# A change to a kernel

A Trainium2 kernel in raw Bass. Each change is traced through the code before it is run; then its result is given, and at the end why.

## The inputs

From the reference program:

~~~python
kernel_name = 'mk_seq_postln_d1_jaxref_r4_95c1f3'
~~~

The reference program's inputs, by name, type and shape:

~~~text
L0_attn_x: float32 [8, 1024, 256]
L0_attn_w_q: float32 [256, 256]
L0_attn_s_q: float32 []
L0_attn_b_q: float32 [256]
L0_attn_w_k: float32 [256, 256]
L0_attn_s_k: float32 []
L0_attn_b_k: float32 [256]
L0_attn_w_v: float32 [256, 256]
L0_attn_s_v: float32 []
L0_attn_b_v: float32 [256]
L0_attn_w_o: float32 [256, 256]
L0_attn_s_o: float32 []
L0_attn_b_o: float32 [256]
L0_ffn_w_gate: float32 [704, 256]
L0_ffn_w_up: float32 [704, 256]
L0_ffn_w_down: float32 [256, 704]
~~~

## The kernel

This version passes the check below. Parts that the changes do not touch are left out, as marked.

~~~python
import itertools
import math
from contextlib import ExitStack
from dataclasses import dataclass
from typing import Callable
import concourse.bass as bass
from concourse import mybir
F32 = mybir.dt.float32
F32R = mybir.dt.float32r
BF16 = mybir.dt.bfloat16
ALU = mybir.AluOpType
ACT = mybir.ActivationFunctionType
AX = mybir.AxisListType
P = 128
BANK = 512
NB, S, H = 8, 1024, 256
T = NB * S
NH, D = 16, 16
I = 704
BLK = 16
HC = H // P
GH = 4
NG = NH // GH
AV = 32
GP = GH // 2
HALF = P // 2
# ... lines 27 to 29 left out
DV = D + 1
NTILES = T // P
KR = SLOTS * D
KM = KR + 2
SCORE_ORDER = (1, 3, 0, 2)
ALONE_ORDER = (1, 0, 3, 2)
RING = 3
PR = 3
PAIRS = 3
LOADS = 16 * 4 * SLOTS
NGR = NB * NG
QH = S // BANK
SB = 16
MU = GH * (S // P)
AHEAD = 6
# ... lines 45 to 50 stand in the diff
FLAT = STEP * 4.0 / 3.0
NUDGE = 1.0 - 2.0 ** -22
PRODUCTS = ((0, 0), (0, 1), (1, 0))
PROJECTED = ((0, 0), (1, 0), (0, 1))
MIDS = ((0.25, 0.5), (0.75, 0.5), (1.25, 0.5), (1.75, 0.5), (2.5, 1.0), (3.5, 1.0), (5.0, 2.0))
# ... lines 56 to 62 left out
class At:
    def __init__(self, r, k, unroll):
        self.r, self.k, self.u = r, k, unroll
    def plus(self, d):
        return At(self.r, self.k + d, self.u)
    def lin(self, a, c=0):
        return a * self.k + c if self.r is None else self.r * (a * self.u) + (a * self.k + c)
    def slot(self, n):
        return self.k % n
    def turn(self, n, a, c=0):
        if self.r is None:
            return a * (self.k // n) + c
        return self.r * (a * (self.u // n)) + (a * (self.k // n) + c)
    def ok(self, n):
        return self.r is not None or 0 <= self.k < n
# ... lines 78 to 86 left out
def wait(eng, sem, n):
    if isinstance(n, int):
        if n > 0:
            eng.wait_ge(sem, n)
    else:
        assert n.min_val > 0
        eng.wait_ge(sem, n)
class Chain:
    def __init__(self, eng, sem, per_step, i):
        self.eng, self.sem, self.n, self.per, self.i = eng, sem, 0, per_step, i
# ... lines 97 to 104 left out
def max_column(u):
    half, pair, t = max_tile_at(u)
    return (half * GP + pair) * (S // P) + t
class MaximaOut:
# ... lines 109 to 113 left out
    def part(self, nc, pool, i):
# ... lines 115 to 120 left out
    def into_stack(self, sp, qs, i):
        sp.wait_ge(self.parted, i.lin(2, 2))
        for part in range(2):
            rows = qs[KR + part:P:HALF, i.slot(RING)].bitcast(F32).rearrange("a j (t b q) -> a (j t) b q", b=P // BQ,
# ... lines 125 to 128 left out
def build(nc, x, w_q, s_q, b_q, w_k, s_k, b_k, w_v, s_v, b_v, w_o, s_o, b_o, w_gate, w_up, w_down, out):
    x_tok = x.rearrange("b s h -> (b s) h")
    out_tok = out.rearrange("b s h -> (b s) h")
    qk_dram = nc.dram_tensor("qk_parts", [2, 2, NB, H, S], F32, kind="Internal").ap()
    ctx_dram = nc.dram_tensor("ctx_raw", [NG, P, T], F32, kind="Internal").ap()
    rden_dram = nc.dram_tensor("rden", [NH, T], F32, kind="Internal").ap()
    with ExitStack() as ctx:
        sb = lambda name, shape, dt=F32: ctx.enter_context(nc.sbuf_tensor(name, shape, dt))
        sem = lambda name: ctx.enter_context(nc.semaphore(name))
        local = lambda inner: lambda name, shape, dt=F32: inner.enter_context(nc.sbuf_tensor(name, shape, dt))
        ps = ctx.enter_context(nc.psum_tensor("ps", [P, 8, BANK], F32))
        ident = sb("ident", [P, P])
        wT = sb("wT", [P, 2, HC, H])
        s_all = sb("s_all", [P, 4])
        b_col = sb("b_col", [P, 2, HC])
        b_row = sb("b_row", [P, 2, H])
        amax_w = sb("amax_w", [P, 3, 8 * H // BLK])
        rcp_w = sb("rcp_w", [P, 3, 8 * H // BLK])
        numbers = sb("numbers", [P, 4])
        qs = sb("qs", [P, RING, GP, S], F32R)
        ks = sb("ks", [P, RING, GP, S], F32R)
        stack_in = [sem(f"stack_in{j}") for j in range(RING)]
        negmax = sb("negmax", [P, RING, MU])
        turned_rows = sb("turned_rows", [P, MU])
        mrow = sb("mrow", [P, 2, MU], F32R)
        craw = sb("craw", [P, QH, BANK])
# ... lines 155 to 160 stand in the diff
        c_in = [sem(f"c_in{j}") for j in range(PAIRS)]
        x_in = [sem(f"x3_in{j}") for j in range(PAIRS)]
        weights_in = [sem(f"weights_in{j}") for j in range(4)]
        qk_consts_in = [sem(f"qk_consts_in{j}") for j in range(2)]
        vo_consts_in = sem("vo_consts_in")
        ffn_w_in = [sem(f"ffn_w_in{j}") for j in range(3)]
        qk_float = sem("qk_float")
        v_ready = sem("v_ready")
        wt_ready = sem("wt_ready")
        wt_split = sem("wt_split")
        scales_done = sem("scales_done")
        with ExitStack() as inner:
            sbi = local(inner)
            vals = sbi("vals", [P, NTILES, NH, DV])
            first = project(nc, sbi, sem, x_tok, (w_q, w_k, w_v, w_o), (s_q, s_k, s_v, s_o), (b_q, b_k, b_v, b_o),
                            (w_gate, w_up, w_down), amax_w, rcp_w, scales_done, qk_dram, vals, ps, ident, wT, s_all, b_col, b_row, numbers, weights_in, qk_consts_in,
                            vo_consts_in, qs, ks, stack_in, negmax, maxima_out, qk_stored, qk_float,
                            v_ready)
        cin = sb("cin", [P, PAIRS, 2, HC, 2 * P])
        xin = sb("xin3", [P, PAIRS, 2, H])
        wguT = sb("wguT", [P, 2, HC, 2 * I], F32R)
# ... lines 182 to 221 stand in the diff
    NCH = T // C
    TJ = C // P
    MAX_FROM = S // C + 2
    MAX_PER = 4
    TURN = MAX_FROM + MU // MAX_PER
    LAST = NTILES - S // P
    MX, QK, VV = 2, 4, 6
    w_nat = (vals[:, LAST:].rearrange("p t h d -> p (t h d)")[:, 0:4 * HC * H]
             .rearrange("p (m c h) -> p m c h", m=4, c=HC))
    xh = qs[:, 2].rearrange("p j n -> p (j n)").rearrange("p (s c n) -> p s c n", s=2, c=HC)
    wqk = sb("wqk", [P, 2, 2, HC, H], F32R)
    xin = sb("xin", [P, 2, TJ, H])
# ... lines 234 to 237 left out
    stage = sb("stage", [P, 8 * H])
# ... lines 239 to 247 left out
    x_in = [sem(f"x_in{j}") for j in range(2)]
# ... lines 249 to 257 left out
    max_read = sem("max_read0")
# ... lines 259 to 276 left out
        return (At(None, k, 2) for k in range(NCH))
# ... lines 278 to 280 left out
    def sync(sp):
        def load_weights(m):
            sp.dma_start(w_nat[:, m], ws[m].rearrange("(c p) i -> p c i", p=P)).then_inc(weights_in[m], 16)
        load_weights(0)
        load_chunk(sp, At(None, 0, 2))
        load_weights(1)
        load_weights(2)
        load_chunk(sp, At(None, 1, 2))
        load_weights(3)
        def first_groups(i):
            for group, queries in ((0, MAX_FROM - 2), (1, TURN - 4)):
                if i.k == queries:
                    for n in range(S // C):
                        sp.wait_ge(qk_stored[n], 64)
                    load_stack(sp, At(None, group, RING), 0, qk_dram, qs, stack_in)
                if i.k == queries + 1:
                    sp.wait_ge(ones_ready, 2)
                    load_stack(sp, At(None, group, RING), 1, qk_dram, ks, stack_in)
        def stage_weights(job):
            if job is None:
                return
            wait(sp, scales_done, 3 * job)
            src = (ffn_ws[2].rearrange("(c p) i -> p c i", p=P) if job == 2
                   else ffn_ws[job].rearrange("(j p) h -> p j h", p=I // 8))
            dst = staged(job).rearrange("p (c i) -> p c i", c=src.shape[1])
            sp.dma_start(dst, src).then_inc(stage_in, 16)
        for i in chunks():
            stage_weights(scale_job(i))
            first_groups(i)
            if i.k == TURN:
                maxima_out.into_stack(sp, qs, At(None, 0, RING))
            for m in range(4):
                sp.wait_ge(qk_split, i.lin(4, m + 1))
                half = qk_dram[m // 2].rearrange("t b (c p) n -> b c p t n", p=P)
                half = half[bass.ds(i.turn(2, 1), 1), m % 2, :, :, i.slot(2) * C:(i.slot(2) + 1) * C]
                sp.dma_start(half.rearrange("b p t n -> (b p) t n"),
                             parts[:, i.slot(2), m].bitcast(F32)).then_inc(qk_stored[i.slot(2)], 16)
    def gpsimd(pool):
        nc.gpsimd.memset(ident[:, :], 0.0).then_inc(ident_zero, 1)
        pool.wait_ge(ident_zero, 1)
        nc.gpsimd.affine_select(out=ident[:, :], in_=ident[:, :], compare_op=ALU.not_equal, fill=1.0, base=0,
                                pattern=[[-1, P]], channel_multiplier=1).then_inc(ident_ready, 1)
        for m in range(2):
            pool.dma_start(s_all[:, m:m + 1], ss[m].partition_broadcast(P)).then_inc(qk_consts_in[m], 16)
            pool.dma_start(b_col[:, m], bs[m].rearrange("(c p) -> p c", p=P),
                           allow_slow_non_contiguous=True).then_inc(qk_consts_in[m], 16)
        for m in range(2, 4):
            pool.dma_start(s_all[:, m:m + 1], ss[m].partition_broadcast(P)).then_inc(vo_consts_in, 16)
            pool.dma_start(b_row[:, m - 2], bs[m].partition_broadcast(P)).then_inc(vo_consts_in, 16)
        pool.wait_ge(ident_ready, 1)
        nc.gpsimd.memset(vals[:, 0:LAST, :, D:DV], 1.0).then_inc(v_ones, 1)
        for n, value in enumerate((EPS, -0.5, 1e-12, FLAT)):
            nc.gpsimd.memset(numbers[:, n:n + 1], value).then_inc(numbers_ready, 1)
        pool.wait_ge(v_ones, 1)
        pool.wait_ge(numbers_ready, 4)
        for half in range(2):
            top = half * HALF
            nc.gpsimd.memset(ks[top + P // 4:top + HALF, :, :, :].bitcast(F32), 1.0).then_inc(ones_ready, 1)
        pool.wait_ge(ones_ready, 2)
        pool.wait_ge(wT_psum, 4)
        nc.gpsimd.memset(vals[:, LAST:, :, D:DV], 1.0).then_inc(v_ones, 1)
        maxima_out.part(nc, pool, At(None, 0, RING))
    def tensor(pe):
        def weights_by_input(m):
# ... lines 345 to 347 left out
            for c in range(HC):
                for o in range(HC):
                    last = nc.tensor.transpose(ps[:, w_bank(m), c * H + o * P:c * H + (o + 1) * P],
                                               w_nat[:, m, o, c * P:(c + 1) * P], ident[:, :])
            last.then_inc(wT_psum, 1)
        def transpose_x(i):
            pe.wait_ge(x_in[i.slot(2)], i.turn(2, 16, 16))
            wait(pe, xT_ready, i.lin(1))
            for c in range(HC):
                for j in range(TJ):
                    last = nc.tensor.transpose(ps[:, c, j * P:(j + 1) * P],
                                               xin[:, i.slot(2), j, c * P:(c + 1) * P], ident[:, :])
            last.then_inc(xT_psum, 1)
        def max_unit(i, k):
# ... lines 362 to 364 left out
            group, t, pair, bank = unit_at(u)
# ... lines 366 to 368 left out
            for half in range(2):
                rows = slice(half * HALF, half * HALF + KR)
                last = nc.tensor.matmul(ps[:, MX + half, :], qs[rows, group, pair, t * P:(t + 1) * P],
# ... lines 372 to 374 left out
        def queries_and_keys(i, m):
            wait(pe, qk_float, i.lin(4, m - 1))
            for n, (a, b) in enumerate(PROJECTED):
# ... lines 378 to 380 left out
                for c in range(HC):
                    last = nc.tensor.matmul(ps[:, QK + m % 2, :], wqk[:, a, m // 2, c, (m % 2) * P:(m % 2 + 1) * P],
# ... lines 383 to 469 left out
    def vector(dve):
        def take_max(i, k):
            u = units(i)[k]
            if u is not None:
                group, t, pair, bank = unit_at(u)
# ... lines 475 to 509 left out
        def values(i, n):
            dve.wait_ge(v_psum, i.lin(2, n + 1))
            for j in (2 * n, 2 * n + 1):
                last = nc.vector.scalar_tensor_tensor(
# ... lines 514 to 554 left out
def invert_sums(nc, dve, i, sums, craw_stored, rden_ready):
    for qh in range(QH):
        dve.wait_ge(craw_stored[qh], i.lin(32, 32))
    nc.vector.reciprocal(sums[:, :, :], sums[:, :, :]).then_inc(rden_ready, 1)
def store_rden(sp, i, rden_dram, sums, rden_ready, rden_stored):
    sp.wait_ge(rden_ready, i.lin(1, 1))
    n = i.lin(1)
    for qh in range(QH):
        dst = rden_dram[bass.ds((n % NG) * GH, GH), bass.ds((n // NG) * S + qh * BANK, BANK)]
        sp.dma_start(dst.rearrange("h (s n) -> h s n", s=SB), sums[:, qh]).then_inc(rden_stored, 16)
def load_context(sp, i, ctx_dram, rden_dram, cin, c_in):
# ... lines 566 to 568 left out
    for c in range(HC):
        sp.dma_start(cin[:, n, 0, c], raw[c, :, :, bass.ds(i.lin(P), 2 * P)]).then_inc(c_in[n], 16)
        sp.dma_start(cin[:, n, 1, c], rden[c, :, bass.ds(i.lin(P), 2 * P)].unsqueeze(1)
                     .to_broadcast([NH // HC, D, 2 * P])).then_inc(c_in[n], 16)
def load_x(sp, i, x_tok, xin, x_in):
    n = (i.k // 2) % PAIRS
    sp.dma_start(xin[:, n], x_tok[bass.ds(i.lin(P), 2 * P), :].rearrange("(j p) h -> p j h", p=P)
                 ).then_inc(x_in[n], 16)
def load_stack(eng, i, side, qk_dram, stack, stack_in):
    n = i.slot(RING)
    groups = qk_dram[side].rearrange("t b (g j a d) n -> t (b g) a d j n", d=D, a=2, j=GP)
    for j, part in enumerate((PARTS_Q, PARTS_K)[side]):
        for half in range(2):
            src = groups[part, bass.ds(i.lin(1), 1), half].rearrange("x d j n -> (x d) j n")
            at = half * HALF + j * D
            eng.dma_start(stack[at:at + D, n].bitcast(F32), src).then_inc(stack_in[n], 16)
def load_stacks(eng, i, qk_dram, qs, ks, stack_in):
    for side, stack in enumerate((qs, ks)):
# ... lines 587 to 593 stand in the diff
    MX, SC, PV = 0, 4, 7
    IC = (I + P - 1) // P
    WB = I // 8
    FQ_PER_GROUP = 8
    FQ_STEPS = 6 * (2 * len(MIDS) + 5)
# ... lines 599 to 627 stand in the diff
                yield g, u
    item = {which: n for n, which in enumerate(items())}
    def groups():
        return (At(None, k, RING) for k in range(-1, NGR))
    def maxima(i, s):
        if s < ST - AHEAD:
            return i.plus(1), 2 * (s + AHEAD)
        return i.plus(2), 2 * (s - (ST - AHEAD))
    def sync(sp):
        projections_done(sp)
        def store(i, qh):
            sp.wait_ge(craw_ready, i.lin(QH, qh + 1))
            n = i.lin(1)
            sp.dma_start(ctx_dram[bass.ds(n % NG, 1), :, bass.ds((n // NG) * S + qh * BANK, BANK)]
                         .rearrange("a p n -> (a p) n"), craw[:, qh]).then_inc(craw_stored[qh], 16)
            if qh == 0:
                wait(sp, rden_stored, i.lin(16 * QH))
            sp.dma_start(sums[:, qh], craw[D:P:AV, qh, :].rearrange("h (s n) -> h s n", s=SB)
                         ).then_inc(craw_stored[qh], 16)
        for i in groups():
            if i.ok(NGR - 2):
                wait(sp, pv_done, i.lin(ST))
                load_stacks(sp, i.plus(2), qk_dram, qs, ks, stack_in)
            if i.k == 0:
                for j in range(2):
                    sp.dma_start(wgu[:, j], ffn_ws[j].rearrange("(j p) h -> p j h", p=WB)).then_inc(ffn_w_in[j], 16)
                sp.dma_start(wd[:, :, :], ffn_ws[2].rearrange("(c p) i -> p c i", p=P)).then_inc(ffn_w_in[2], 16)
            if i.plus(-1).ok(NGR):
                store_rden(sp, i.plus(-1), rden_dram, sums, rden_ready, rden_stored)
            if i.ok(NGR):
                store(i, 0)
            if i.ok(NGR - 1):
                maxima_out.into_stack(sp, qs, i.plus(1))
            if i.k == NGR - 1:
                for qh in range(QH):
                    sp.wait_ge(craw_stored[qh], 32 * (NGR - 1))
                sp.wait_ge(rden_stored, 16 * QH * (NGR - 1))
                sp.wait_ge(pv_done, ST * (NGR - NG))
                for n in range(0, 2 * (PAIRS - 1), 2):
                    load_context(sp, At(None, n, 2), ctx_dram, rden_dram, cin, c_in)
                    load_x(sp, At(None, n, 2), x_tok, xin, x_in)
            if i.ok(NGR):
                store(i, 1)
    def tensor(pe):
        def max_due(i, u):
            if u == 0:
                pe.wait_ge(stack_in[i.slot(RING)], i.turn(RING, LOADS, LOADS))
            wait(pe, max_read, item[i.k, u] - 1)
        def max_bank(i, u, bank):
            half, pair, t = max_tile_at(u)
            rows = slice(half * HALF, half * HALF + KR)
            return nc.tensor.matmul(ps[:, MX + 2 * (item[i.k, u] % 2) + bank, :],
                                    qs[rows, i.slot(RING), pair, t * P:(t + 1) * P],
                                    ks[rows, i.slot(RING), pair, bank * BANK:(bank + 1) * BANK],
                                    start=True, stop=True)
        def score_tile(i, s, n):
# ... lines 684 to 697 stand in the diff
        def max_and_scores(j, u, ahead, first):
            if j is not None:
                max_due(j, u)
            for bank in range(QH):
                if j is not None:
                    last = max_bank(j, u, bank)
                    if bank == QH - 1:
                        last.then_inc(max_psum, 1)
                if ahead is not None:
                    score_tile(*ahead, first + bank)
        def values(i, s, half):
            qh, kt = divmod(s, KT)
            cols = slice(half * BANK // 2, (half + 1) * BANK // 2)
            if half == 0:
                pe.wait_ge(prob_ready, i.lin(ST * GH, (s + 1) * GH))
                if kt == 0:
                    wait(pe, craw_ready, i.lin(QH, qh))
                if i.k == 0 and s == 0:
                    pe.wait_ge(v_ready, 2 * (T // BANK))
            for h in range(GH):
                last = nc.tensor.matmul(ps[h * AV:h * AV + DV, PV, cols],
                                        vals[:, i.k // NG * KT + kt, i.k % NG * GH + h, :],
                                        prob[:, prob_slot(i, s), h, cols], start=kt == 0 and half == 0,
# ... lines 721 to 726 stand in the diff
                ahead = ahead if ahead[0].ok(NGR) else None
                j, u = maxima(i, s)
# ... lines 729 to 738 stand in the diff
                max_and_scores(j, u + 1, ahead, 2)
                if before[0].ok(NGR):
# ... lines 741 to 772 stand in the diff
            wait(act, craw_stored[qh], i.lin(32))
            nc.scalar.activation(craw[:, qh], ps[:, PV, :], ACT.Copy).then_inc(craw_ready, 1)
        for i in groups():
            for s in range(ST):
                j, t = (i.plus(1), 0) if s == ST - 1 else (i, s + 1)
                before, qh = (i, s // KT - 1) if s else (i.plus(-1), QH - 1)
                if j.ok(NGR):
                    exps(j, t, range(0, GH - 1))
                if s % KT == 0 and before.ok(NGR):
# ... lines 782 to 808 stand in the diff
                for u in (first, first + 1):
                    if j.ok(NGR):
                        bank = MX + 2 * (item[j.k, u] % 2)
                        dve.wait_ge(max_psum, j.lin(MU, u + 1 - MU - LEAD))
                        nc.vector.tensor_reduce(negmax[:, j.slot(RING), max_column(u):max_column(u) + 1],
                                                ps[:, bank:bank + 2, :], AX.XY, ALU.max,
                                                negate=True).then_inc(max_read, 1)
# ... lines 816 to 829 stand in the diff
        def link(ins):
            n[0] += 1
            ins.then_inc(fq_chain, 1)
            pool.wait_ge(fq_chain, n[0])
            if n[0] % FQ_PER_GROUP == 0:
                next_maxima()
        def next_maxima():
            maxima_out.part(nc, pool, At(None, group[0], RING))
# ... lines 838 to 840 left out
        pool.wait_ge(scales_done, 9)
        for job in range(3):
            pool.wait_ge(ffn_w_in[job], 16)
        for job, half in itertools.product(range(3), range(2)):
# ... lines 845 to 866 left out
def feed_buffers(sb):
    IC = (I + P - 1) // P
# ... lines 869 to 877 left out
    bend_of_h = sb("bend_of_h", [P, I])
    xm = sb("xm", [P, H], BF16)
    xqT = sb("xqT", [P, 2, HC, P], F32R)
    hs = sb("hs", [P, 2, 3, NBH])
    hm = sb("hm", [P, 2, I], BF16)
    hg = sb("hg", [P, I])
    hq = sb("hq", [P, I])
# ... lines 885 to 909 stand in the diff
    z = take(2, H)
    names = ("xb_ready ctxT_ready wo_psum wo_used mv1_ready rstd1_ready "
             "x1_ready xsum_ready xgrid_ready xq_ready xt_psum xqT_high xqT_ready xn_ready xm_ready xbend_ready hn_ready hm_ready hbend_ready gate_psum up_psum silu_ready h_made "
             "hsum_ready hgrid_ready hq_ready hT_psum hT_ready dn_psum z_used mv2_ready rstd2_ready fin_ready "
             "stats1_ready stats2_ready gx_chain gh_chain pow1_chain pow2_chain shift1_chain shift2_chain").split()
    sems = {name: sem(name) for name in names}
# ... lines 916 to 935 stand in the diff
            t = i.plus(-7)
            if t.ok(NT):
                due(sp, "fin_ready", t.lin(1, 1))
                sp.dma_start(out_tok[bass.ds(t.lin(P), P), :], fin[:, t.slot(2)]
# ... lines 940 to 946 stand in the diff
            for c in range(HC):
                last = nc.tensor.matmul(ps[:, WO, 0:H], ctxT[:, t.slot(2), c, :], wT[:, 1, c, :],
                                        start=c == 0, stop=c == HC - 1)
            last.then_inc(sems["wo_psum"], 1)
        def gate_and_up(t):
            due(pe, "xqT_ready", t.lin(1, 1))
            due(pe, "h_made", t.lin(1))
            for n0 in range(0, 2 * I, BANK):
                n1 = min(n0 + BANK, 2 * I)
                for n, (a, b) in enumerate(PRODUCTS):
                    for c in range(HC):
                        last = nc.tensor.matmul(ps[:, GU + n0 // BANK, 0:n1 - n0], xqT[:, a, c, :],
                                                wguT[:, b, c, n0:n1], start=n == 0 and c == 0,
                                                stop=n == len(PRODUCTS) - 1 and c == HC - 1)
                if n0 < I <= n1:
                    last.then_inc(sems["gate_psum"], 1)
            last.then_inc(sems["up_psum"], 1)
        def h_by_width(t):
            due(pe, "hq_ready", t.lin(1, 1))
            for c in range(IC):
                rows = min(P, I - c * P)
                last = nc.tensor.transpose(ps[0:rows, HT + c // 4, (c % 4) * P:(c % 4 + 1) * P],
                                           hq[:, c * P:c * P + rows], ident[:, :])
                if c in (3, IC - 1):
                    last.then_inc(sems["hT_psum"], 1)
        def down(t):
            due(pe, "z_used", t.lin(1))
            for c in range(IC):
                if c in (0, 4):
                    pe.wait_ge(sems["hT_ready"], t.lin(2, 1 + c // 4))
                rows = min(P, I - c * P)
                last = nc.tensor.matmul(ps[:, DN, 0:H], hT[0:rows, c, :], wdT[0:rows, c, :],
                                        start=c == 0, stop=c == IC - 1)
            last.then_inc(sems["dn_psum"], 1)
# ... lines 981 to 998 stand in the diff
            link(nc.scalar.activation(centre[:, n, 1:2], centre[:, n, 0:1], ACT.Copy, scale=rstd[:, n, 1:2]))
            link.close()
        def output(t):
            due(act, "rstd2_ready", t.lin(1, 1))
            shift(t, 1, "shift2_chain")
            wait(act, stored[t.slot(2)], t.turn(2, 16))
# ... lines 1005 to 1017 left out
        def copy_hT(t):
            act.wait_ge(sems["hT_psum"], t.lin(2, 1))
            due(act, "dn_psum", t.lin(1))
            nc.scalar.activation(hT[:, 0:4, :].rearrange("p c n -> p (c n)"), ps[:, HT, :],
                                 ACT.Copy).then_inc(sems["hT_ready"], 1)
            act.wait_ge(sems["hT_psum"], t.lin(2, 2))
            rows = I % P
            nc.scalar.activation(hT[:, 4, :], ps[:, HT + 1, 0:P], ACT.Copy)
            nc.scalar.activation(hT[0:rows, 5, :], ps[0:rows, HT + 1, P:2 * P],
                                 ACT.Copy).then_inc(sems["hT_ready"], 1)
        def bend_x(t):
# ... lines 1029 to 1033 left out
            nc.scalar.activation(xm[:, :], bend_of_x[:, :], ACT.Identity,
                                 bias=numbers[:, 3:4]).then_inc(sems["xm_ready"], 1)
        def bend_h(t):
# ... lines 1037 to 1042 left out
            nc.scalar.activation(hm[:, n], bend_of_h[:, :], ACT.Identity,
                                 bias=numbers[:, 3:4]).then_inc(sems["hm_ready"], 1)
        def copy_xqT(t):
            due(act, "xt_psum", t.lin(1, 1))
# ... lines 1047 to 1058 stand in the diff
                self.t, self.chain, self.src, self.blocks, self.norm, self.magic = (
                    t, sems[chain], src, blocks, norm, magic)
            def after(self, n):
# ... lines 1062 to 1074 left out
            def divide(self):
                self.after(3)
                n = self.blocks.shape[2]
                return nc.vector.scalar_tensor_tensor(
                    out=by(self.norm), in0=by(self.src), scalar=NUDGE,
                    in1=self.blocks[:, 2].unsqueeze(2).to_broadcast([P, n, BLK]), op0=ALU.mult,
                    op1=ALU.mult)
# ... lines 1082 to 1089 stand in the diff
            n4 = t4.slot(2)
            gh = Grid(t4, "gh_chain", h[:, :], hs[:, n4], hn[:, n4], hm[:, n4])
            if on4:
# ... lines 1093 to 1098 left out
            if on3:
                due(dve, "xqT_high", t3.lin(1, 1))
                nc.vector.tensor_tensor(xqT[:, 1].rearrange("p c n -> p (c n)"), ps[:, XT, 0:H],
                                        xqT[:, 0].rearrange("p c n -> p (c n)").bitcast(F32),
                                        ALU.subtract).then_inc(sems["xqT_ready"], 1)
# ... lines 1104 to 1130 left out
            if on2:
                due(dve, "xsum_ready", t2.lin(1, 1))
                nc.vector.tensor_tensor(xg[:, :], xn[:, :], xm[:, :],
                                        ALU.subtract).then_inc(sems["xgrid_ready"], 1)
# ... lines 1135 to 1144 left out
            if on3:
                due(dve, "silu_ready", t3.lin(1, 1))
                due(dve, "up_psum", t3.lin(1, 1))
                up = ps[:, GU:GU + 3, :].rearrange("p b n -> p (b n)")[:, I:2 * I]
                nc.vector.tensor_tensor(h[:, :], sg[:, :], up, ALU.mult).then_inc(sems["h_made"], 1)
            if on6:
# ... lines 1151 to 1164 stand in the diff
                pool.wait_ge(c_in[pair], i.turn(2 * PAIRS, 32 * HC, 32 * HC))
                due(pool, "wo_psum", i.lin(1, -1))
                raw, rcp = (cin[:, pair, part, :, half * P:(half + 1) * P] for part in range(2))
                nc.gpsimd.tensor_tensor(ctxT[:, n], raw, rcp,
                                        ALU.mult).then_inc(sems["ctxT_ready"], 1)
            if i.ok(NT):
                pool.wait_ge(x_in[pair], i.turn(2 * PAIRS, 16, 16))
                due(pool, "wo_used", i.lin(1, -1))
                nc.gpsimd.tensor_tensor(xb[:, i.slot(2)], xin[:, pair, half], b_row[:, 1],
# ... lines 1174 to 1188 left out
            if t.ok(NT):
                due(pool, "hsum_ready", t.lin(1, 1))
                nc.gpsimd.tensor_tensor(hg[:, :], hn[:, t.slot(2)], hm[:, t.slot(2)],
                                        ALU.subtract).then_inc(sems["hgrid_ready"], 1)
                due(pool, "hgrid_ready", t.lin(1, 1))
                wait(pool, sems["hT_psum"], t.lin(2))
# ... lines 1195 to 1223 left out
~~~

## The check

Each version is built for the chip and then run in the instruction-level simulator with its race detector on. The run must end, and the outputs must be finite and agree with the reference within bounds. A version can fail by a data race, a semaphore race, a deadlock, NaN or inf, wrong values, a read of memory that it has not written, or a refusal by the build. The simulator fills memory that was never written with NaN and refuses most reads of bytes that still belong to an earlier tile.

## Change 1, to the kernel above

~~~diff
--- before.py
+++ after.py
@@ -45,6 +45,8 @@
 LEAD = 2 * AHEAD
 BQ = 32
 ARRIVED = 16 * 2 * (P // BQ)
+FILL = 3
+TILES_RUN = NTILES + 7
 EPS = 1e-5
 STEP = 2.0 ** 22
 BEND = (STEP / 6.0) ** 0.5
@@ -155,6 +157,7 @@
         sums = sb("sums", [GH * SB, QH, BANK // SB])
         maxima_out = MaximaOut(turned_rows, mrow, sem("mrow_turned"), sem("mrow_parted"), sem("mrow_in"))
         qk_stored = [sem(f"qk_stored{j}") for j in range(2)]
+        craw_ready = sem("craw_ready")
         craw_stored = [sem(f"craw_stored{j}") for j in range(QH)]
         rden_ready = sem("rden_ready")
         rden_stored = sem("rden_stored")
@@ -182,40 +185,42 @@
         wdT = sb("wdT", [P, (I + P - 1) // P, H])
         buffers = feed_buffers(sb)
         room = sb("room", [P, PR * GH * BANK])
+        fq = sb("fq", [P, 3 * 4 * H])
+        third = feed(nc, sem, room, fq, buffers, x_tok, ctx_dram, rden_dram, out_tok, ps, ident, wT, s_all, b_row,
+                     wguT, wdT, wt_ready, wt_split, numbers, sums, craw_ready, craw_stored, rden_ready, rden_stored,
+                     cin, xin, c_in, x_in)
         with ExitStack() as inner:
             second = attend(nc, local(inner), sem, room, qk_dram, vals, ctx_dram, rden_dram, ps, ident,
-                            (w_gate, w_up, w_down), amax_w, rcp_w, scales_done, ffn_w_in, wguT, wdT, qs, ks, stack_in, negmax, maxima_out,
-                            qk_stored, qk_float, v_ready, wt_ready, wt_split, craw, sums, craw_stored,
-                            rden_ready, rden_stored, x_tok, cin, xin, c_in, x_in)
-        third = feed(nc, sb, sem, room, buffers, x_tok, ctx_dram, rden_dram, out_tok, ps, ident, wT, s_all, b_row,
-                     wguT, wdT, wt_ready, wt_split, numbers, sums, craw_stored, rden_ready, rden_stored, cin, xin,
-                     c_in, x_in)
+                            (w_gate, w_up, w_down), amax_w, rcp_w, scales_done, ffn_w_in, wguT, wdT, qs, ks, stack_in,
+                            negmax, maxima_out, qk_stored, qk_float, v_ready, wt_ready, wt_split, craw, sums,
+                            craw_ready, craw_stored, rden_ready, rden_stored, x_tok, cin, xin, c_in, x_in,
+                            [fq[:, j * 4 * H:(j + 1) * 4 * H] for j in range(3)], third)
         with nc.Block() as block:
             @block.sync
             def _(sp):
                 first.sync(sp)
                 second.sync(sp)
-                third.sync(sp)
+                third.sync(sp, range(TILES_RUN))
             @block.gpsimd
             def _(pool):
                 first.gpsimd(pool)
                 second.gpsimd(pool)
-                third.gpsimd(pool)
+                third.gpsimd(pool, range(TILES_RUN))
             @block.tensor
             def _(pe):
                 first.tensor(pe)
                 second.tensor(pe)
-                third.tensor(pe)
+                third.tensor(pe, range(FILL, TILES_RUN))
             @block.scalar
             def _(act):
                 first.scalar(act)
                 second.scalar(act)
-                third.scalar(act)
+                third.scalar(act, range(FILL, TILES_RUN))
             @block.vector
             def _(dve):
                 first.vector(dve)
                 second.vector(dve)
-                third.vector(dve)
+                third.vector(dve, range(FILL, TILES_RUN))
 def project(nc, sb, sem, x_tok, ws, ss, bs, ffn_ws, amax_w, rcp_w, scales_done, qk_dram, vals, ps, ident, wT, s_all, b_col, b_row, numbers, weights_in,
             qk_consts_in, vo_consts_in, qs, ks, stack_in, negmax, maxima_out, qk_stored, qk_float, v_ready):
     C = BANK
@@ -587,7 +592,7 @@
         load_stack(eng, i, side, qk_dram, stack, stack_in)
 def attend(nc, sb, sem, room, qk_dram, vals, ctx_dram, rden_dram, ps, ident, ffn_ws, amax_w, rcp_w,
            scales_done, ffn_w_in, wguT, wdT, qs, ks, stack_in, negmax, maxima_out, qk_stored, qk_float, v_ready, wt_ready, wt_split, craw, sums,
-           craw_stored, rden_ready, rden_stored, x_tok, cin, xin, c_in, x_in):
+           craw_ready, craw_stored, rden_ready, rden_stored, x_tok, cin, xin, c_in, x_in, fq, fill):
     KT = S // P
     ST = QH * KT
     SRING = 3
@@ -599,29 +604,38 @@
     prob = room[:, :].rearrange("p (r h n) -> p r h n", r=PR, h=GH)
     wgu = sb("wgu", [WB, 2, 8, H])
     wd = sb("wd", [P, HC, I])
-    fq = [sb(f"fq{j}", [P, 4 * H]) for j in range(3)]
     max_psum = sem("max_psum")
     max_read = sem("max_read")
     score_psum = sem("score_psum")
     prob_ready = sem("prob_ready")
     pv_done = sem("pv_done")
-    craw_ready = sem("craw_ready")
     fq_chain = sem("fq_chain")
     wt_psum = sem("wt_psum")
     def projections_done(eng):
         for j in range(2):
             eng.wait_ge(qk_stored[j], 64 * (T // BANK // 2))
         eng.wait_ge(v_ready, 2 * (T // BANK))
-    def alone(i):
-        return i.k == NGR - 1
-    def score_order(i):
-        return ALONE_ORDER if alone(i) else SCORE_ORDER
-    def score_bank(i, n):
-        return n % PV if alone(i) else SC + (i.k * ST * GH + n) % SRING
+    BARE = (NGR - 1) * ST - AHEAD
+    BARE_BANKS = (0, 2, 3, 4)
+    WT = 5
+    WEIGHT_UNITS = 2 * HC + IC // 2
+    WEIGHTS_AT = BARE + 2
+    FILL_AT = {(NGR - 1) * ST + 5: 1, (NGR - 1) * ST + 8: 2}
+    FILL_ACT = {(NGR - 1) * ST + 8: 1, (NGR - 1) * ST + 11: 2}
+    def number(i, s):
+        return i.k * ST + s
+    def paired(i, s):
+        return number(i, s) > BARE
+    def score_order(i, s):
+        return ALONE_ORDER if paired(i, s) else SCORE_ORDER
+    def score_bank(i, s, n):
+        if paired(i, s):
+            return BARE_BANKS[((number(i, s) - BARE - 1) * GH + n) % len(BARE_BANKS)]
+        return SC + (number(i, s) * GH + n) % SRING
     def prob_slot(i, s):
         return (i.k * ST + s) % PR
-    def scores_due(i, n):
-        return max(n - (PV - 1), 0) if alone(i) else n - (SRING - 1)
+    def scores_due(i, s, n):
+        return s * GH + n - (len(BARE_BANKS) if paired(i, s) else SRING) + 1
     def items():
         for g in range(1, NGR):
             for u in range(LEAD if g == 1 else 0, MU):
@@ -684,14 +698,16 @@
             slot = i.slot(RING)
             if s == 0 and n == 0:
                 pe.wait_ge(maxima_out.arrived, i.lin(ARRIVED, ARRIVED))
-            wait(pe, prob_ready, i.lin(ST * GH, scores_due(i, s * GH + n)))
+            wait(pe, prob_ready, i.lin(ST * GH, scores_due(i, s, n)))
+            if number(i, s) == BARE + 1 and n == 0:
+                pe.wait_ge(max_read, len(item))
             if i.k == 0 and s * GH + n < SRING:
                 pe.wait_ge(qk_float, 4 * (T // BANK) - 1 + n % 2)
                 pe.wait_ge(v_ready, 2 * (T // BANK) - 1)
             qh, kt = divmod(s, KT)
-            pair, half = divmod(score_order(i)[n], 2)
+            pair, half = divmod(score_order(i, s)[n], 2)
             rows = slice(half * HALF, half * HALF + KM)
-            nc.tensor.matmul(ps[:, score_bank(i, s * GH + n), :],
+            nc.tensor.matmul(ps[:, score_bank(i, s, n), :],
                              ks[rows, slot, pair, kt * P:(kt + 1) * P],
                              qs[rows, slot, pair, qh * BANK:(qh + 1) * BANK],
                              start=True, stop=True).then_inc(score_psum, 1)
@@ -721,6 +737,25 @@
                                         stop=kt == KT - 1 and half == 1)
             if half == 1:
                 last.then_inc(pv_done, 1)
+        def weights_across(u):
+            if u == 0:
+                pe.wait_ge(fq_chain, FQ_STEPS)
+            if u < 2 * HC:
+                m, c = divmod(u, HC)
+                wait(pe, wt_split, u)
+                for j in range(8):
+                    last = nc.tensor.transpose(ps[:, WT + j // 4, (j % 4) * WB:(j % 4 + 1) * WB],
+                                               wgu[:, m, j, c * P:(c + 1) * P], ident[0:WB, 0:WB])
+            else:
+                n = u - 2 * HC
+                pe.wait_ge(wt_split, 2 * HC)
+                pe.wait_ge(wt_ready, u)
+                for c in (2 * n, 2 * n + 1):
+                    rows = min(P, I - c * P)
+                    for o in range(HC):
+                        last = nc.tensor.transpose(ps[0:rows, WT, (c % 2) * H + o * P:(c % 2) * H + (o + 1) * P],
+                                                   wd[:, o, c * P:c * P + rows], ident[:, :])
+            last.then_inc(wt_psum, 1)
         for i in groups():
             for s in range(ST - 1 if i.k < 0 else 0, ST):
                 ahead = (i.plus(1), 0) if s == ST - 1 else (i, s + 1)
@@ -729,10 +764,14 @@
                 j = j if j.ok(NGR) and i.k >= 0 else None
                 max_and_scores(j, u, ahead, 0)
                 before = (i, s - 1) if s else (i.plus(-1), ST - 1)
-                if alone(i):
+                if number(i, s) >= BARE:
                     max_and_scores(None, None, ahead, 2)
                     for half in range(2):
                         values(*before, half)
+                    if 0 <= number(i, s) - WEIGHTS_AT < WEIGHT_UNITS:
+                        weights_across(number(i, s) - WEIGHTS_AT)
+                    if number(i, s) in FILL_AT:
+                        fill.tensor(pe, [FILL_AT[number(i, s)]])
                     continue
                 if before[0].ok(NGR):
                     values(*before, 0)
@@ -741,32 +780,13 @@
                     values(*before, 1)
         for half in range(2):
             values(At(None, NGR - 1, RING), ST - 1, half)
-        pe.wait_ge(fq_chain, FQ_STEPS)
-        for m in range(2):
-            if m == 1:
-                pe.wait_ge(craw_ready, QH * NGR)
-            for c in range(HC):
-                for j in range(8):
-                    last = nc.tensor.transpose(
-                        ps[:, 4 * m + 2 * c + j // 4, (j % 4) * WB:(j % 4 + 1) * WB],
-                        wgu[:, m, j, c * P:(c + 1) * P], ident[0:WB, 0:WB])
-                last.then_inc(wt_psum, 1)
-        for n in range(IC // 2):
-            pe.wait_ge(wt_ready, n + 1)
-            pe.wait_ge(wt_split, n + 1)
-            for c in (2 * n, 2 * n + 1):
-                rows = min(P, I - c * P)
-                for o in range(HC):
-                    last = nc.tensor.transpose(ps[0:rows, 2 * n, (c % 2) * H + o * P:(c % 2) * H + (o + 1) * P],
-                                               wd[:, o, c * P:c * P + rows], ident[:, :])
-            last.then_inc(wt_psum, 1)
     def scalar(act):
         def exps(i, s, tiles):
             wait(act, pv_done, i.lin(ST, s - (PR - 1)))
             for n in tiles:
                 act.wait_ge(score_psum, i.lin(ST * GH, s * GH + n + 1))
-                nc.scalar.activation(prob[:, prob_slot(i, s), score_order(i)[n], :],
-                                     ps[:, score_bank(i, s * GH + n), :],
+                nc.scalar.activation(prob[:, prob_slot(i, s), score_order(i, s)[n], :],
+                                     ps[:, score_bank(i, s, n), :],
                                      ACT.Exp, scale=float(D) ** -0.5).then_inc(prob_ready, 1)
         def copy_values(i, qh):
             act.wait_ge(pv_done, i.lin(ST, (qh + 1) * KT))
@@ -782,27 +802,36 @@
                     copy_values(before, qh)
                 if j.ok(NGR):
                     exps(j, t, range(GH - 1, GH))
+                if number(i, s) in FILL_ACT:
+                    fill.scalar(act, [FILL_ACT[number(i, s)]])
         copy_values(At(None, NGR - 1, RING), QH - 1)
-        for m in range(2):
-            for c in range(HC):
-                act.wait_ge(wt_psum, 2 * m + c + 1)
-                b0 = 4 * m + 2 * c
-                nc.scalar.activation(wguT[:, 0, c, m * I:(m + 1) * I].rearrange("p (b n) -> p b n", b=2),
-                                     ps[:, b0:b0 + 2, 0:4 * WB], ACT.Copy).then_inc(wt_ready, 1)
-        for n in range(IC // 2):
-            act.wait_ge(wt_psum, 4 + n + 1)
+    def vector(dve):
+        def weight_across(u):
+            dve.wait_ge(wt_psum, u + 1)
+            if u < 2 * HC:
+                m, c = divmod(u, HC)
+                across = ps[:, WT:WT + 2, 0:4 * WB]
+                high, low = (wguT[:, part, c, m * I:(m + 1) * I].rearrange("p (b n) -> p b n", b=2)
+                             for part in range(2))
+                nc.vector.tensor_copy(high, across).then_inc(wt_ready, 1)
+                dve.wait_ge(wt_ready, u + 1)
+                nc.vector.tensor_tensor(low, across, high.bitcast(F32), ALU.subtract).then_inc(wt_split, 1)
+                return
+            n = u - 2 * HC
             full = 2 if (2 * n + 2) * P <= I else 1
-            last = nc.scalar.activation(wdT[:, 2 * n:2 * n + full, :],
-                                        ps[:, 2 * n, 0:full * H].rearrange("p (c o) -> p c o", o=H), ACT.Copy)
+            last = nc.vector.tensor_copy(wdT[:, 2 * n:2 * n + full, :],
+                                         ps[:, WT, 0:full * H].rearrange("p (c o) -> p c o", o=H))
             if full == 1:
                 rows = I - (2 * n + 1) * P
-                last = nc.scalar.activation(wdT[0:rows, 2 * n + 1, :], ps[0:rows, 2 * n, H:2 * H], ACT.Copy)
+                last = nc.vector.tensor_copy(wdT[0:rows, 2 * n + 1, :], ps[0:rows, WT, H:2 * H])
             last.then_inc(wt_ready, 1)
-    def vector(dve):
         for i in groups():
             if i.k < 0:
                 continue
             for s in range(ST):
+                if i.k == NGR - 1 and s == 4:
+                    for u in range(WEIGHT_UNITS):
+                        weight_across(u)
                 if s == 4 and i.plus(-1).ok(NGR):
                     invert_sums(nc, dve, i.plus(-1), sums, craw_stored, rden_ready)
                 j, first = maxima(i, s)
@@ -816,14 +845,7 @@
                     if s == ST - AHEAD and u == 0 and i.ok(NGR - 1):
                         dve.wait_ge(max_read, item[i.k + 1, MU - 1] + 1)
                         maxima_out.turn(nc, dve, negmax, i.plus(1))
-        for m in range(2):
-            for c in range(HC):
-                dve.wait_ge(wt_ready, 2 * m + c + 1)
-                b0 = 4 * m + 2 * c
-                high, low = (wguT[:, part, c, m * I:(m + 1) * I].rearrange("p (b n) -> p b n", b=2)
-                             for part in range(2))
-                nc.vector.tensor_tensor(low, ps[:, b0:b0 + 2, 0:4 * WB], high.bitcast(F32),
-                                        ALU.subtract).then_inc(wt_split, 1)
+        fill.vector(dve, range(FILL))
     def gpsimd(pool):
         n = [0]
         group = [1]
@@ -885,25 +907,31 @@
     hT = sb("hT", [P, IC, P])
     fin = sb("fin", [P, 2, H])
     return xb, ctxT, stats, mv, rstd, centre, xs, bend_of_x, bend_of_h, xm, xqT, hs, hm, hg, hq, hT, fin
-def feed(nc, sb, sem, room, buffers, x_tok, ctx_dram, rden_dram, out_tok, ps, ident, wT, s_all, b_row, wguT, wdT,
-         wt_ready, wt_split, numbers, sums, craw_stored, rden_ready, rden_stored, cin, xin, c_in, x_in):
+def feed(nc, sem, room, first_room, buffers, x_tok, ctx_dram, rden_dram, out_tok, ps, ident, wT, s_all, b_row, wguT, wdT,
+         wt_ready, wt_split, numbers, sums, craw_ready, craw_stored, rden_ready, rden_stored, cin, xin, c_in, x_in):
     NT = T // P
     IC = (I + P - 1) // P
     DN, WO, HT, GU, XT = 0, 1, 2, 4, 7
     U = 6
     NBX, NBH = H // BLK, I // BLK
-    taken = [0]
-    def take(*shape):
-        at = taken[0]
-        taken[0] = at + math.prod(shape)
-        part = room[:, at:taken[0]]
-        return part if len(shape) == 1 else part.rearrange("p (a b) -> p a b", a=shape[0])
+    RDEN_IN, RDEN_OUT = 6, 8
+    RDEN_DUE = NT - S // P - 2 * PAIRS
+    def takes(room):
+        taken = [0]
+        def take(*shape):
+            at = taken[0]
+            taken[0] = at + math.prod(shape)
+            part = room[:, at:taken[0]]
+            return part if len(shape) == 1 else part.rearrange("p (a b) -> p a b", a=shape[0])
+        return take
+    take = takes(first_room)
     (xb, ctxT, stats, mv, rstd, centre, xs, bend_of_x, bend_of_h, xm, xqT, hs, hm, hg, hq, hT, fin) = buffers
     y = take(H)
     x1 = take(U, H)
     xn = take(H)
     xg = take(H)
     xq = take(H)
+    take = takes(room)
     sg = take(I)
     h = take(I)
     hn = take(2, I)
@@ -916,20 +944,21 @@
     stored = [sem(f"stored{j}") for j in range(2)]
     def due(eng, name, n):
         wait(eng, sems[name], min(n, NT) if isinstance(n, int) else n)
-    def each(eng):
-        return (At(None, k, U) for k in range(NT + 7))
-    def sync(sp):
+    def each(ks):
+        return (At(None, k, U) for k in ks)
+    def sync(sp, ks):
         def load(i):
             due(sp, "ctxT_ready", i.lin(1, 2 - 2 * PAIRS))
             load_context(sp, i, ctx_dram, rden_dram, cin, c_in)
             due(sp, "xb_ready", i.lin(1, 2 - 2 * PAIRS))
             load_x(sp, i, x_tok, xin, x_in)
-        store_rden(sp, At(None, NGR - 1, U), rden_dram, sums, rden_ready, rden_stored)
-        for i in each(sp):
+        for i in each(ks):
+            if i.k == RDEN_OUT:
+                store_rden(sp, At(None, NGR - 1, U), rden_dram, sums, rden_ready, rden_stored)
             t = i.plus(2 * (PAIRS - 1))
             if i.k % 2 == 0 and t.ok(NT):
                 load(t)
-            if i.r is None and i.k == 0:
+            if i.k == RDEN_DUE:
                 for qh in range(QH):
                     sp.wait_ge(craw_stored[qh], 32 * NGR)
                 sp.wait_ge(rden_stored, 16 * QH * NGR)
@@ -940,7 +969,7 @@
                              ).then_inc(stored[t.slot(2)], 16)
         for j in range(2):
             sp.wait_ge(stored[j], 16 * (NT // 2))
-    def tensor(pe):
+    def tensor(pe, ks):
         def output_projection(t):
             due(pe, "ctxT_ready", t.lin(1, 1))
             due(pe, "wo_used", t.lin(1))
@@ -981,18 +1010,22 @@
         def x1_by_width(t):
             due(pe, "xq_ready", t.lin(1, 1))
             due(pe, "xqT_ready", t.lin(1))
+            if t.k == 0:
+                pe.wait_ge(craw_ready, QH * NGR)
             for c in range(HC):
                 last = nc.tensor.transpose(ps[:, XT, c * P:(c + 1) * P], xq[:, c * P:(c + 1) * P],
                                            ident[:, :])
             last.then_inc(sems["xt_psum"], 1)
-        pe.wait_ge(wt_ready, 4 + IC // 2)
-        pe.wait_ge(wt_split, 4)
-        for i in each(pe):
-            for lag, stage in ((3, x1_by_width), (1, output_projection), (6, down), (3, gate_and_up),
-                               (5, h_by_width)):
+        for i in each(ks):
+            order = ((3, x1_by_width), (1, output_projection), (6, down), (3, gate_and_up), (5, h_by_width))
+            if i.k == FILL:
+                pe.wait_ge(wt_ready, 4 + IC // 2)
+                pe.wait_ge(wt_split, 4)
+                order = (order[1], order[0]) + order[2:]
+            for lag, stage in order:
                 if i.plus(-lag).ok(NT):
                     stage(i.plus(-lag))
-    def scalar(act):
+    def scalar(act, ks):
         def shift(t, n, chain):
             link = Chain(act, sems[chain], 2, t)
             link(nc.scalar.activation(centre[:, n, 0:1], mv[:, n, 0:1], ACT.Copy, scale=-1.0))
@@ -1047,12 +1080,12 @@
             due(act, "up_psum", t.lin(1))
             nc.scalar.activation(xqT[:, 0].rearrange("p c n -> p (c n)"), ps[:, XT, 0:H],
                                  ACT.Copy).then_inc(sems["xqT_high"], 1)
-        for i in each(act):
+        for i in each(ks):
             for lag, stage in ((3, copy_xqT), (7, output), (2, bend_x), (4, bend_h), (3, silu), (5, copy_hT),
                                (1, x1_normal)):
                 if i.plus(-lag).ok(NT):
                     stage(i.plus(-lag))
-    def vector(dve):
+    def vector(dve, ks):
         by = lambda a: a.rearrange("p (n e) -> p n e", e=BLK)
         class Grid:
             def __init__(self, t, chain, src, blocks, norm, magic):
@@ -1082,8 +1115,9 @@
             def add(self, bent):
                 due(dve, bent, self.t.lin(1, 1))
                 return nc.vector.tensor_tensor(self.norm, self.norm, self.magic, ALU.add)
-        invert_sums(nc, dve, At(None, NGR - 1, U), sums, craw_stored, rden_ready)
-        for i in each(dve):
+        for i in each(ks):
+            if i.k == RDEN_IN:
+                invert_sums(nc, dve, At(None, NGR - 1, U), sums, craw_stored, rden_ready)
             t1, t2, t3, t4, t6 = (i.plus(-lag) for lag in (1, 2, 3, 4, 6))
             on1, on2, on3, on4, on6 = (t.ok(NT) for t in (t1, t2, t3, t4, t6))
             gx = Grid(t2, "gx_chain", x1[:, t2.slot(U)], xs, xn[:, :], xm[:, :])
@@ -1151,14 +1185,14 @@
                 due(dve, "stats2_ready", t6.lin(1, 1))
                 due(dve, "fin_ready", t6.lin(1))
                 nc.vector.bn_aggr(mv[:, 1], stats[:, 1]).then_inc(sems["mv2_ready"], 1)
-    def gpsimd(pool):
+    def gpsimd(pool, ks):
         def power(t, n, chain, name):
             link = Chain(pool, sems[chain], 1, t)
             link(nc.gpsimd.tensor_tensor(rstd[:, n, 0:1], mv[:, n, 1:2], numbers[:, 0:1], ALU.add))
             nc.gpsimd.tensor_tensor(rstd[:, n, 1:2], rstd[:, n, 0:1], numbers[:, 1:2],
                                     ALU.pow).then_inc(sems[name], 1)
             link.close()
-        for i in each(pool):
+        for i in each(ks):
             if i.ok(NT):
                 n = i.slot(2)
                 pair, half = (i.k // 2) % PAIRS, i.k % 2
~~~

### Trace

1. Hunks in order.
- Constants: `FILL = 3`, `TILES_RUN = NTILES + 7` = 71.
- `craw_ready` moves from `attend` to `build`.
- `fq` becomes one `[P, 3*4*H]` buffer in `build`. `feed` is built before `attend`, and `third` goes in as `fill`. The blocks call `third.*` with ranges.
- `attend` constants: `BARE`, `BARE_BANKS` (0,2,3,4), `WT` 5, `FILL_AT`, `FILL_ACT`, plus score order, bank and due by step number.
- `score_tile`: new due count and a wait on all of `max_read`.
- `weights_across` on TensorE inside the group loop, banks 5 and 6; the old tail block is removed.
- TensorE loop: bare path from `BARE`, weight units, `fill.tensor`.
- ScalarE: `fill.scalar` in the loop, weight copies removed. VectorE: `weight_across`, then `fill.vector(dve, range(FILL))`.
- `feed`: y, x1, xn, xg, xq in `fq`; the rest in `room`; last rden work at k = 6 and 8; a `craw_ready` wait in `x1_by_width`; stage order changed at k = 3.

2. Numbers: NGR = 32, KT = 8, ST = 16, GH = 4, MU = 32. `BARE = 31*16 - 6` = 490, which is group 30, s = 10. In `maxima`, s = 9 of group 30 gives group 31 units 30 and 31; s = 10 gives group 32, which is not ok. Does the bare path drop a maximum? No: `j = j if j.ok(NGR) and i.k >= 0 else None` is None from 490 on.

3. Score banks at the change of scheme. Step 490 has global tiles 1960..1963, in banks 5, 6, 4, 5 by `% SRING`. Step 491 uses 0, 2, 3, 4. Banks 0, 2 and 3 held maxima; `if number(i, s) == BARE + 1 and n == 0: pe.wait_ge(max_read, len(item))` waits for every reduce. Bank 4 goes to tile 1967, whose wait is `s*GH + n - 4 + 1`, that is `prob_ready >= 1964`, so tiles through 1963 were read. Later each bank returns after four tiles, and the wait covers tile g-4. Closed.

4. Does the depth of four block the score loop itself? At step s TensorE issues scores for s+1; n = 3 needs all exps of step s. Those wait for `pv_done` of `s - (PR - 1)`, meaning values through s-3, which were issued earlier. It closes.

5. Weight units run at 492..498. Bank 5 was last read for tile 1963, and the scores issued at step 491 already demanded `prob_ready >= 1968`. Unit u waits `wt_split` u, and units 4..6 wait `wt_ready` u; the VectorE side increments exactly those after reading bank 5 or 5 and 6. Does VectorE get there while TensorE waits? Its code sits at group 31, s = 4, but after the turn for group 31 at group 30, s = 10 it has no other wait, so it arrives. The `tensor_copy` and `tensor_tensor` each take one PSUM input, which the Trainium skill's PSUM page allows, and write SBUF. Closed.

6. Room. `fq` holds 3072 floats; y 256, x1 1536, xn, xg, xq 256 each make 2560. `fq` was already live throughout `attend`, so the peak does not grow from it. Could a `feed` write into `fq` meet the pool's quantiser? `fill.vector` comes after `weight_across`, whose `wt_psum` comes after `pe.wait_ge(fq_chain, FQ_STEPS)`. Ordered.

7. The first fill on TensorE. `FILL_AT = {(NGR - 1) * ST + 5: 1, ...}` puts it at 501: group 31, s = 5, after `values(*before, half)` with before = (31, 4). With k = 1 only lag 1 is in range, so the stage is `output_projection(0)`, and its first line is `due(pe, "ctxT_ready", t.lin(1, 1))`: wait for 1. `due` gives min(1, 64) = 1, a real wait. Who raises it?

8. `ctxT_ready` is raised by the pool's multiply in `feed`, after `pool.wait_ge(c_in[pair], i.turn(2 * PAIRS, 32 * HC, 32 * HC))`. For k = 0 that is `c_in[0] >= 64`, raised by four DMAs of `load_context` for tile 0. The feed's own `sync` starts at tile `2 * (PAIRS - 1)` = 4, so tile 0 is loaded only in the `attend` sync, under `if i.k == NGR - 1`. Could that load run early? In the group body of k = 31 the order is `store_rden(30)`, `store(i, 0)`, then the load block. `store(i, 0)` begins with `sp.wait_ge(craw_ready, i.lin(QH, qh + 1))` = 2*31 + 1 = 63.

9. When does `craw_ready` reach 63? Only `copy_values` raises it, once per half of a group: 62 after group 30, 63 after (31, 0). That copy runs in ScalarE's loop at s = 8 and starts with `act.wait_ge(pv_done, i.lin(ST, (qh + 1) * KT))` = 496 + 8 = 504. `pv_done` rises once per `values(..., 1)`. At TensorE step 501 the values of steps 0..500 have been issued, so `pv_done` stops at 501. Steps 501, 502 and 503 are multiplied at loop numbers 502, 503 and 504, all behind the fill in TensorE's program.

10. Can TensorE pass the wait? The tensor-engine page of the Trainium skill says only LDWEIGHTS is pulled ahead and that matmuls start in program order; the wait on `ctxT_ready` stands in TensorE's own stream, so the later `values` are not issued. The circle:
- TensorE at 501 waits for `ctxT_ready` 1;
- the pool waits for `c_in[0]` 64;
- sync waits for `craw_ready` 63, before issuing the load;
- ScalarE waits for `pv_done` 504;
- TensorE has given 501.
No other increment of `c_in`, `ctxT_ready` or `craw_ready` is printed, and the printed `attend` sync has no load before the store. The circle depends on no timing.

11. Is anything before 501 stuck first? Sync's `store_rden(30)` needs `rden_ready` 31, from `invert_sums` for group 30, which VectorE runs after the weight units; those end at TensorE 498. It needs `craw_stored` 992, from stores of group 30 issued earlier. So the run reaches 501.

12. Remaining places. The second fill at 504 needs `wo_used` 1 from VectorE's `fill.vector`, and would follow the first. `FILL_ACT` 504 comes in ScalarE after `copy_values(31, 0)` in the same iteration, so it is not part of the circle. The `pe.wait_ge(craw_ready, QH * NGR)` in `x1_by_width` protects bank 7 from the last copy, and ScalarE issues that copy right after its loop. Bank 1 of the fill is outside `BARE_BANKS`, the weight banks and bank 7, and its earlier maxima were read by step 3's wait.

13. Weighing: banks, counts and buffer sharing close. The circle of step 10 is met on every schedule, with no race or bad value shown before it. The forecast is a hang with TensorE at its first fill.

Verdict before the run: it deadlocks (chance of passing: 4 in 100).

### Result

The version deadlocked.

~~~text
DeadlockException: Deadlock detected!
simulate(): machine quiescent with 49 timeline(s) still parked — deadlock:
  core 0 I-1214: parked on SemWait { wait: SyncWait { sync_type: semaphore, id: 108, ant_name: Some("craw_ready"), wait_mode: sem_ge_imm, wait_value: Some(63), wait_reg: None }, receive_overhead_ns: 0 }
  core 0 I-16172: parked on SemWait { wait: SyncWait { sync_type: semaphore, id: 156, ant_name: Some("ctxT_ready"), wait_mode: sem_ge_imm, wait_value: Some(1), wait_reg: None }, receive_overhead_ns: 29 }
  core 0 I-2001: parked on SemWait { wait: SyncWait { sync_type: semaphore, id: 113, ant_name: Some("c_in0"), wait_mode: sem_ge_imm, wait_value: Some(64), wait_reg: None }, receive_overhead_ns: 35 }
[cut]
~~~

## Trying a fix

Step 10's circle is what the message shows: `craw_ready` 63 is sync in `store(i, 0)`, `c_in0` 64 the pool, `ctxT_ready` 1 TensorE's first fill. The rest is cut. The repair must issue the tile loads before that store; their own waits need nothing from group 31.

~~~diff
--- before.py
+++ after.py
@@ -669,8 +669,4 @@
             if i.plus(-1).ok(NGR):
                 store_rden(sp, i.plus(-1), rden_dram, sums, rden_ready, rden_stored)
-            if i.ok(NGR):
-                store(i, 0)
-            if i.ok(NGR - 1):
-                maxima_out.into_stack(sp, qs, i.plus(1))
             if i.k == NGR - 1:
                 for qh in range(QH):
@@ -681,4 +677,8 @@
                     load_context(sp, At(None, n, 2), ctx_dram, rden_dram, cin, c_in)
                     load_x(sp, At(None, n, 2), x_tok, xin, x_in)
+            if i.ok(NGR):
+                store(i, 0)
+            if i.ok(NGR - 1):
+                maxima_out.into_stack(sp, qs, i.plus(1))
             if i.ok(NGR):
                 store(i, 1)
~~~

The moved waits ask for 992 on `craw_stored` and `rden_stored`, from group 30, and `pv_done` 448. All are reached without the fill: `invert_sums` for group 30 follows the weight units, which end at TensorE step 498. The loads then feed the pool, and step 501 proceeds. The main risk is a second fault behind it: left-out `feed` stages in the fills at steps 504 and 507, or buffers that share bytes with `vals`. A pass is likelier than not. Chance of passing: 77 in 100.

The patched version passed the check.

The pass confirms that the moved loads break the circle and cure the fault; the patched version was not run on a chip. The try's "need nothing from group 31" is false: `rden_stored` 992 needs `invert_sums` for group 30, which VectorE runs in its group 31 pass, behind weight units up to step 498. None of that needs the fill, or any work that TensorE issues after it. Given up: the first `craw` store of group 31 now queues behind these waits.

## Why change 1 failed

The deciding rule comes from the code: a wait holds everything later in its own stream, so a load queued behind a wait cannot serve another engine at a point which that engine must pass before it does the work that the wait needs.

A chip would hang too, since the circle consists of semaphore waits (not run). In the kernel before change 1 the late load was harmless: TensorE entered `feed` only after all its `values`.

The trace in hindsight. Steps 7 to 9 decided it, with the circle that step 10 draws from them.

Step 10 is false in "ScalarE waits for `pv_done` 504". Before that copy ScalarE must do the exps of step 503, which need `score_psum` 31·64+7·4+1 = 2013. TensorE stopped after the scores of step 502, a count of 2012, so ScalarE parks there, at s = 6. The circle still closes, at an earlier wait.

Step 5 is false in "Unit u waits `wt_split` u" for units 5 and 6: they wait for `wt_split` 2·HC = 4, the highest count it reaches, and for `wt_ready` u. Its conclusion stands, since `wt_ready` u covers the earlier reads of bank 5.

Step 12's "needs `wo_used` 1 from VectorE's `fill.vector`" rests on left-out lines for the increment. The later accesses, which the failing run did not reach, are backed by the pass of the patched version.

To carry over. When a stage is moved earlier into another phase's instruction stream, follow each of its waits back through the engines that feed it, and check that no producer is queued behind a wait that needs later work of the waiting engine.
